# A change to a kernel

A Trainium2 kernel in raw Bass. Each change is traced through the code before it is run; then its result is given, and at the end why.

## The inputs

From the reference program:

~~~python
kernel_name = 'mk_conv_seq_d4_conv_nhwc512_r4_7338f1'
~~~

The reference program's inputs, by name, type and shape:

~~~text
x: float32 [8, 32, 32, 128]
L0_conv_gn_scale: float32 [128]
L0_conv_gn_bias: float32 [128]
L0_conv_w_qkv: float32 [128, 384]
L0_conv_w_out: float32 [128, 128]
L0_conv_b_out: float32 [128]
L1_conv_t: float32 [8]
L1_conv_gn_scale: float32 [128]
L1_conv_gn_bias: float32 [128]
L1_conv_w_qkv: float32 [128, 384]
L1_conv_b_qkv: float32 [384]
L1_conv_w_out: float32 [128, 128]
L1_conv_b_out: float32 [128]
L2_conv_ln_g: float32 [128]
L2_conv_ln_b: float32 [128]
L2_conv_Wq: float32 [128, 128]
L2_conv_bq: float32 [128]
L2_conv_Wk: float32 [128, 128]
L2_conv_bk: float32 [128]
L2_conv_Wv: float32 [128, 128]
L2_conv_bv: float32 [128]
L2_conv_Wp: float32 [128, 128]
L2_conv_bp: float32 [128]
L3_conv_gamma: float32 [128]
L3_conv_beta: float32 [128]
L3_conv_wq: float32 [128, 128]
L3_conv_bq: float32 [128]
L3_conv_wk: float32 [128, 128]
L3_conv_bk: float32 [128]
L3_conv_wv: float32 [128, 128]
L3_conv_bv: float32 [128]
L3_conv_wp: float32 [128, 128]
L3_conv_bp: float32 [128]
~~~

## The kernel

This version passes the check below. Parts that the changes do not touch are left out, as marked.

~~~python
from contextlib import ExitStack
import numpy as np
import concourse.bass as bass
from concourse import mybir
P = 128
IMAGES, TOKENS, CHANNELS = 8, 1024, 128
PAIR = 2
STAGES = 8
NEXT = STAGES
HEAD_STAGES = 4
HEADS, HD = 8, 16
GROUP = 4
KT = TOKENS // P
HALF = TOKENS // 2
# ... lines 15 to 22 stand in the diff
FULL_SCALE = float(CHANNELS) ** -0.5
GN_EPS, LN_EPS = 1e-5, 1e-3
# ... lines 25 to 34 left out
LN_STAGES = [4, 5]
NO_BANK = ("stats", "apply", "ln")
def layer_of(s):
    return s % STAGES // 2
def projections(s):
    return [(n, s) for n in ("k0", "k1", "q0", "q1", "v0", "v1")]
def head_chunks():
    at = {}
    def put(slot, *names):
        at.setdefault(slot, []).extend(names)
    put(2, ("in0", 1))
    put(3, ("in1", 1))
    for s in range(HEAD_STAGES):
# ... lines 48 to 54 left out
        else:
            for i, n in zip((5, 6, 7, 8, 9), ("turn0", "turn1", "ln", "back0", "back1")):
                put(a + i, (n, s + 1))
# ... lines 58 to 100 stand in the diff
    FIRST = [("in0", NEXT), ("in1", NEXT), ("stats", NEXT), ("gn1", NEXT), ("gn2", NEXT),
             ("apply", NEXT), *projections(NEXT)]
    def __init__(self, main, then):
        self.main, self.then = main, then
        self.heads, self.fulls, self.tiles = head_chunks(), full_chunks(then), tile_slots()
        self.order = []
# ... lines 107 to 171 stand in the diff
def attention_blocks(nc, x, weights, vectors, v_bias, averages, out):
    with ExitStack() as ctx:
# ... lines 174 to 184 left out
        qbias = sb("qbias", [P, 4])
# ... lines 186 to 191 left out
        hT = sb("hT", [P, PAIR, TOKENS])
        xtok = sb("xtok", [P, KT, CHANNELS])
        q32 = sb("q32", [P, PAIR, TOKENS])
        k32 = sb("k32", [P, PAIR, TOKENS])
        q_parts = sb("q_parts", [P, 3, 2, HALF], BF16)
        k_parts = sb("k_parts", [P, 3, 2, HALF], BF16)
        rest = sb("rest", [P, HALF])
# ... lines 199 to 203 left out
        o_turn = sb("o_turn", [P, 2, HALF // 32, 32])
        o_scale = sb("o_scale", [P, 2, HALF // 32, 32])
# ... lines 206 to 210 left out
        stats = sb("stats", [P, KT, nc.vector.BN_STATS_DIM])
# ... lines 212 to 217 left out
        gscale = sb("gscale", [P, 1])
        gshift = sb("gshift", [P, 2])
        neg_max1 = sb("neg_max1", [P, 4])
        sum1 = sb("sum1", [P, 4])
        inv1 = sb("inv1", [P, 4])
        qs = q_stack[:, :].rearrange("p (i a h t) -> p i a h t", i=PAIR, a=2, h=HEADS)
        ks = k_stack[:, :].rearrange("p (i a h t) -> p i a h t", i=PAIR, a=2, h=HEADS)
        p_full = probs[:, 0, :, :].rearrange("p (n a) k -> p n (a k)", n=2)
        pT_full = [q_stack[:, HEADS * TOKENS:].bitcast(F32).rearrange("p (k q) -> p k q", k=QT),
                   probs[:, 1:3, :, :].rearrange("p n (m a) k -> p (n m) (a k)", m=2)]
        ident = avg[:, 2 * P:3 * P]
        group_avg = {0: avg[:, 0:P], 1: avg[:, P:2 * P], 3: avg[:, P:2 * P]}
        def w_of(layer, n):
            return w[:, (3 * layer + n) * P:(3 * layer + n + 1) * P]
        def w_out(layer, g=0):
            n = 12 + (2 * layer + g if layer < 2 else 2 + layer)
            return w[:, n * P:(n + 1) * P]
        def vec_of(layer, n):
            return vec[:, 5 * layer + n:5 * layer + n + 1]
        pairs = psum("pairs", [P, 2, 2, HALF])
        outs = psum("outs", [P, HALF])
        work = psum("work", [P, WORK_BANKS, HALF])
        scratch = {n: nc.dram_tensor(f"{n}_scratch", [3, 2 * HEADS, HD, HALF], BF16, kind="Internal").ap()
# ... lines 241 to 245 left out
        bank_read = sem("bank_read")
# ... lines 247 to 257 left out
        shift_in = sem("shift_in")
        pair_full = sem("pair_full")
        exp_done = sem("exp_done")
        pv_done = sem("pv_done")
        o_turned = sem("o_turned")
# ... lines 263 to 267 left out
        f_exp = sem("f_exp")
        f_inv = sem("f_inv")
        f_norm = sem("f_norm")
        f_turned = sem("f_turned")
        f_copied = [sem("f_copied_lo"), sem("f_copied_hi")]
        f_pv = sem("f_pv")
        f_out = sem("f_out")
        y_stored = sem("y_stored")
        def run(plan, loads, stores):
            use = plan.use
            main, then = plan.main, plan.then
# ... lines 279 to 282 left out
            def x_of(s):
                return x_next[:, :] if s == NEXT else xT[:, s % 2, :]
            def tiles_of(half):
# ... lines 286 to 293 stand in the diff
                    def load_images():
                        for i, image in enumerate(loads):
                            sp.dma_start(xin[:, i, :, :], image).then_inc(image_loaded, 16)
                    def stack(s):
                        n_th = plan.head_stages.index(s)
                        for i, (n, parts) in enumerate((("k", k_parts), ("q", q_parts))):
                            sp.wait_ge(split, 12 * n_th + 6 * (i + 1))
                            for j in range(3):
                                to = scratch[n][j].rearrange("(a h) r t -> (h r) a t", a=2)
# ... lines 303 to 310 left out
                    def shift(r):
                        first = GROUP * (r // 2 % 2)
                        sp.wait_ge(bank_read, use["shift", r] + 1)
                        for j in range(SHIFT):
                            row = qs[STACK + j:STACK + j + 1, r // 4 % 2, r % 2, first:first + GROUP, :]
                            sp.dma_start(row.rearrange("o h (n q) -> o (h n) q", n=QT),
                                         shift_parts[:, j, :]).then_inc(shift_in, 16)
                    def store(i, image):
                        sp.wait_ge(bank_read, use["turned1", STAGES - PAIR + i] + 1)
                        sp.dma_start(image, result_of(i)).then_inc(y_stored, 16)
                    if not main:
                        load_images()
                        sp.dma_start(avg[:, :], averages).then_inc(setup_loads, 16)
                        sp.dma_start(vec[:, :], vectors).then_inc(setup_loads, 16)
# ... lines 325 to 346 stand in the diff
                def _(pool):
                    def inverse_root(s):
                        n = KT if s in LN_STAGES else 1
                        if s in LN_STAGES:
                            pool.wait_ge(ln_step, LN_STEPS * LN_STAGES.index(s) + 3)
                        else:
                            pool.wait_ge(bank_read, use["gn2", s] + 1)
# ... lines 354 to 366 stand in the diff
                        pool.wait_ge(split, done + 2)
                        nc.gpsimd.tensor_tensor(parts[:, 2, t, :], rest[:, :], parts[:, 1, t, :],
# ... lines 369 to 381 left out
                    for s in range(HEAD_STAGES):
# ... lines 383 to 389 left out
                        if s + 1 == HEAD_STAGES:
                            scale_outputs(4 * s)
# ... lines 392 to 402 stand in the diff
                    def chunk(name, s):
                        kind, half, layer = kind_of(name), half_of(name), layer_of(s)
                        if kind not in ("in", "turn", "back", "q", "k", "shift", "turned"):
                            return
                        cols = slice(HALF * half, HALF * (half + 1))
                        bank = bank_of(name, s)
                        by_token = bank.rearrange("p (j c) -> p j c", c=CHANNELS)
                        if kind == "shift" and s > plan.rounds[0]:
                            act.wait_ge(shift_in, 32 * plan.rounds.index(s))
                        act.wait_ge(bank_full, use[name, s] + 1)
                        if kind == "in":
                            nc.scalar.copy(x_of(s)[:, cols], bank).then_inc(bank_read, 1)
                        elif kind == "turn":
                            nc.scalar.copy(xtok[:, tiles_of(half), :], by_token).then_inc(bank_read, 1)
                        elif kind == "back":
                            nc.scalar.activation(hT[:, s % 2, cols], bank, ACT.Identity,
# ... lines 419 to 429 stand in the diff
                                                            bias=bias, scale=scale)
                            last.then_inc(bank_read, 1)
                        elif kind == "shift":
                            nc.scalar.copy(shift_parts[:, 0, :], bank[0:TILES // 2, 0:P]
                                           ).then_inc(shift_hi, 1)
                        elif kind == "turned":
                            nc.scalar.copy(result_of(s)[:, tiles_of(half), :], by_token
                                           ).then_inc(bank_read, 1)
                    def exp(u, n):
# ... lines 439 to 442 left out
                        nc.scalar.activation(probs[:, u % PROB_RING, 2 * n:2 * n + 2, :],
                                             pairs[:, t % 2, :, :], ACT.Exp, scale=HEAD_SCALE
                                             ).then_inc(exp_done, 1)
# ... lines 446 to 458 stand in the diff
                        act.wait_ge(qbias_ready, 4)
                        for kind, key in plan.order:
                            if kind == "chunk":
                                chunk(*key)
                        return
                    for slot in range(SLOTS):
                        exp(slot, 0)
# ... lines 466 to 497 stand in the diff
                        kind, half, layer = kind_of(name), half_of(name), layer_of(s)
                        cols = slice(HALF * half, HALF * (half + 1))
                        if s in plan.gn_stages:
                            step0 = GN_STEPS * plan.gn_stages.index(s)
                        if kind == "stats":
                            source = ("in1", s) if s in (1, NEXT) else ("out1", s - 2)
                            dve.wait_ge(bank_read, use[source] + 1)
# ... lines 505 to 524 left out
                        elif kind == "apply":
                            dve.wait_ge(rstd_ready, plan.stages.index(s) + 1)
                            nc.vector.tensor_tensor(gscale[:, :], rstd[:, 0:1], vec_of(layer, 0),
                                                    ALU.mult).then_inc(gn_step, 1)
                            dve.wait_ge(gn_step, step0 + 6)
                            nc.vector.tensor_tensor(gshift[:, 0:1], gmean[:, :], gscale[:, :], ALU.mult
                                                    ).then_inc(gn_step, 1)
                            dve.wait_ge(gn_step, step0 + 7)
# ... lines 533 to 539 stand in the diff
                            step0 = LN_STEPS * LN_STAGES.index(s)
                            dve.wait_ge(bank_read, use["turn1", s] + 1)
                            for j in range(KT):
                                last = nc.vector.bn_stats(stats[:, j, :], xtok[:, j, :])
                            last.then_inc(ln_step, 1)
                            dve.wait_ge(ln_step, step0 + 1)
                            for j in range(KT):
                                last = nc.vector.bn_aggr(mv[:, j, :], stats[:, j, :])
# ... lines 548 to 599 left out
                    def turn_outputs(r):
                        dve.wait_ge(pv_done, KT * (r + 1))
                        if r >= 2:
                            dve.wait_ge(o_scaled, r - 1)
                        nc.vector.transpose(o_turn[:, r % 2, :, :].rearrange("p b c -> p (b c)"),
                                            outs[:, :]).then_inc(o_turned, 1)
                        dve.wait_ge(o_turned, r + 1)
                        nc.vector.reciprocal(o_inv[:, r % 2, :], o_turn[:, r % 2, :, HD]
                                             ).then_inc(o_inverse, 1)
                    def turn_back(r):
                        half = slice(HALF * (r % 2), HALF * (r % 2 + 1))
                        dve.wait_ge(o_scaled, r + 1)
                        nc.vector.transpose(oT[:, r // 2 % 2, half],
                                            o_scale[:, r % 2, :, :].rearrange("p b c -> p (b c)")
                                            ).then_inc(o_ready, 1)
                    def full_max(n):
                        dve.wait_ge(f_scores, n + 1)
# ... lines 617 to 622 stand in the diff
                        nc.vector.memset(k_stack[STACK:STACK + SHIFT, :].bitcast(F32), TWO_ONES)
                        dve.wait_ge(setup_loads, 64)
                        for layer in range(4):
                            scale = 1.0 if layer < 2 else FULL_SCALE
                            nc.vector.tensor_scalar(qbias[:, layer:layer + 1], vec_of(layer, 2), scale,
                                                    None, ALU.mult).then_inc(qbias_ready, 1)
# ... lines 629 to 634 left out
                    for slot in range(SLOTS):
# ... lines 636 to 638 left out
                        if r >= 0 and slot % KT == (7 if r % 4 < 2 else 3):
                            turn_back(r)
                        for t in plan.tiles.get(slot, []):
# ... lines 642 to 688 stand in the diff
                        kind, half, layer = kind_of(name), half_of(name), layer_of(s)
                        if kind in NO_BANK:
                            return
                        cols = slice(HALF * half, HALF * (half + 1))
                        bank = bank_of(name, s)
                        wait_for_bank(("chunk", (name, s)))
                        if use[name, s] >= 1:
                            pe.wait_ge(bank_read, use[name, s])
# ... lines 697 to 702 left out
                        elif kind == "gn1":
                            pe.wait_ge(gn_step, GN_STEPS * plan.gn_stages.index(s) + 3)
                            last = nc.tensor.matmul(bank[:, 0:1], group_avg[layer], mv[:, 0, 0:1],
                                                    start=True, stop=True)
                        elif kind == "gn2":
                            pe.wait_ge(gn_step, GN_STEPS * plan.gn_stages.index(s) + 5)
                            last = nc.tensor.matmul(bank[:, 0:1], group_avg[layer], var_in[:, :],
                                                    start=True, stop=True)
                        elif kind in ("q", "k"):
# ... lines 712 to 723 stand in the diff
                            last = nc.tensor.transpose(bank[0:TILES // 2, 0:P], neg_max[:, s % 2, :],
                                                       ident)
                        elif kind == "out":
                            if s < HEAD_STAGES:
                                pe.wait_ge(o_ready, 4 * s + 2 + half + 1)
                                for g in range(2):
                                    last = nc.tensor.matmul(bank, w_out(layer, g), oT[:, g, cols],
                                                            start=g == 0, stop=g == 1)
                            else:
                                pe.wait_ge(f_out, 2 * (s - HEAD_STAGES) + half + 1)
                                last = nc.tensor.matmul(bank, w_out(layer), oT[:, 0, cols],
                                                        start=True, stop=True)
                        elif kind in ("turn", "turned"):
                            pe.wait_ge(bank_read, use["out1", s - 2 if kind == "turn" else s] + 1)
                            for j in range(QT):
                                t = QT * half + j
                                last = nc.tensor.transpose(bank[:, P * j:P * (j + 1)],
                                                           xT[:, s % 2, P * t:P * (t + 1)], ident)
                        elif kind == "back":
                            pe.wait_ge(ln_step, LN_STEPS * (LN_STAGES.index(s) + 1))
                            for j in range(QT):
                                last = nc.tensor.transpose(bank[:, P * j:P * (j + 1)],
                                                           xtok[:, QT * half + j, :], ident)
                        last.then_inc(bank_full, 1)
                    def score_tile(r, n):
                        i, head = r // 4 % 2, GROUP * (r // 2 % 2) + n // KT
                        t, keys = n // 2 % QT, n % 2
                        if n == 0 and r % 4 == 0:
                            stage = r // 4 if r < ROUNDS else NEXT
                            for name in "kq":
                                pe.wait_ge(stacked[name], 96 * (plan.head_stages.index(stage) + 1))
                        wait_for_bank(("tile", (r, n)))
                        nc.tensor.matmul(work[:, plan.bank["tile", (r, n)], :],
                                         qs[0:STACK, i, r % 2, head, P * t:P * (t + 1)],
                                         ks[0:STACK, i, keys, head, :],
# ... lines 759 to 766 stand in the diff
                            head = GROUP * (r // 2 % 2) + 2 * n + h
                            last = nc.tensor.matmul(
# ... lines 769 to 772 left out
                        last.then_inc(pair_full, 1)
                    def values(u):
                        r, key = u // KT, u % KT
                        pe.wait_ge(exp_done, 2 * (u + 1))
                        if key == 0 and r > 0:
                            pe.wait_ge(o_turned, r)
                        for h in range(GROUP):
                            last = nc.tensor.matmul(outs[2 * HD * h:2 * HD * (h + 1), :],
                                                    v_heads[:, r // 4 % 2, key,
                                                            GROUP * (r // 2 % 2) + h, :],
# ... lines 783 to 793 stand in the diff
                                                    q32[:, s % 2, P * t:P * (t + 1)],
# ... lines 795 to 805 stand in the diff
                        m = s - HEAD_STAGES
                        if k == 0:
                            copied = KT * m + (half + 1) * QT
# ... lines 809 to 815 stand in the diff
                                                start=k == 0, stop=k == KT - 1)
                        if k == KT - 1:
                            last.then_inc(f_pv, 1)
                    def do(kind, key):
                        if kind == "chunk":
                            chunk(*key)
                        elif kind == "tile":
                            score_tile(*key)
                        elif kind == "pair":
# ... lines 825 to 864 stand in the diff
        def images(tensor, first):
            return [image_at(tensor, first + i) for i in range(PAIR)]
        run(Plan(main=False, then=True), images(x, 0), [])
        with nc.Fori(0, IMAGES // PAIR - 1) as step:
            run(Plan(main=True, then=True), images(x, step * PAIR + PAIR), images(out, step * PAIR))
        run(Plan(main=True, then=False), [], images(out, IMAGES - PAIR))
# ... lines 871 to 912 left out
~~~

## The check

Each version is built for the chip and then run in the instruction-level simulator with its race detector on. The run must end, and the outputs must be finite and agree with the reference within bounds. A version can fail by a data race, a semaphore race, a deadlock, NaN or inf, wrong values, a read of memory that it has not written, or a refusal by the build. The simulator fills memory that was never written with NaN and refuses most reads of bytes that still belong to an earlier tile.

## Change 1, to the kernel above

~~~diff
--- before.py
+++ after.py
@@ -15,8 +15,10 @@
 QT = KT // 2
 ROUNDS = 4 * HEAD_STAGES
 SLOTS = KT * ROUNDS
+FULL_TILES = KT * (STAGES - HEAD_STAGES)
 TILES = GROUP * KT
 AHEAD = 3
+FIRST_ROUNDS = 2
 PROB_RING = 3
 WORK_BANKS = 3
 HEAD_SCALE = float(HD) ** -0.5
@@ -58,43 +60,51 @@
         for i, n in enumerate(projections(s + 1)):
             put(a + 9 + i, n)
     put(SLOTS - 4, ("out0", HEAD_STAGES - 1))
-    for r in range(1, ROUNDS):
-        put(KT * (r - 1) + (5 if r > 1 else 6), ("shift", r))
+    for r in range(FIRST_ROUNDS, ROUNDS):
+        put(KT * (r - 1) + 5, ("shift", r))
     return at
 def full_chunks(then):
     at = {}
     def put(s, t, *names):
         at.setdefault((s, t), []).extend(names)
     for s in range(HEAD_STAGES, STAGES):
-        if s > HEAD_STAGES:
-            put(s, 0, ("out0", s - 1))
-        put(s, 1 if s > HEAD_STAGES else 0, ("out1", s - 1))
         n = s + 1
-        if n in LN_STAGES:
+        if s == HEAD_STAGES:
+            put(s, 0.5, ("out1", s - 1))
             put(s, 1, ("turn0", n), ("turn1", n))
             put(s, 2, ("ln", n))
-            put(s, 3, ("back0", n), ("back1", n))
-        elif n < STAGES:
-            put(s, 2, ("stats", n), ("gn1", n))
-            put(s, 3, ("gn2", n), ("apply", n))
+            put(s, 3, ("back0", n))
+            put(s, 3.5, ("back1", n))
+        else:
+            put(s, 0, ("out0", s - 1))
+            put(s, 3, ("out1", s - 1))
+            if n < STAGES:
+                put(s, 3.5, ("stats", n))
+                put(s, 4, ("gn1", n))
+                put(s, 4.5, ("gn2", n))
+                put(s, 4.5, ("apply", n))
         if n < STAGES:
-            for i, c in enumerate(projections(n)):
-                put(s, 4 + i // 2, c)
+            for c, t in zip(projections(n), (5, 5, 5.5, 5.5, 6.5, 7.5)):
+                put(s, t, c)
     if then:
-        put(STAGES - 2, 6, ("in0", NEXT))
-        put(STAGES - 2, 7, ("in1", NEXT))
-        put(STAGES - 1, 0, ("stats", NEXT), ("gn1", NEXT))
-        put(STAGES - 1, 1, ("gn2", NEXT), ("apply", NEXT))
-        for i, c in enumerate(projections(NEXT)):
-            put(STAGES - 1, 2 + i // 2, c)
-    put(STAGES - 1, 5, ("turned0", STAGES - 2))
-    put(STAGES - 1, 6, ("turned1", STAGES - 2))
+        put(HEAD_STAGES, 6, ("in0", NEXT))
+        put(HEAD_STAGES, 7, ("in1", NEXT))
+        s = HEAD_STAGES + 1
+        put(s, 0, ("stats", NEXT))
+        put(s, 0.5, ("gn1", NEXT))
+        put(s, 1, ("gn2", NEXT), ("apply", NEXT))
+        for c, t in zip(projections(NEXT), (1.5, 2, 2, 2.5, 6, 7)):
+            put(s, t, c)
+        put(STAGES - 1, 5.5, ("shift", ROUNDS))
+    put(STAGES - 1, 4.5, ("turned0", STAGES - 2))
+    put(STAGES - 1, 5, ("turned1", STAGES - 2))
     return at
 def tile_slots():
     at = {}
-    for r in range(1, ROUNDS):
+    for r in range(FIRST_ROUNDS, ROUNDS):
         for n in range(TILES):
-            slot = KT * (r - 1) - AHEAD + n // GROUP if r > 1 else 6 * n // TILES
+            slot = KT * (r - 1) - AHEAD
+            slot = slot + n // GROUP if r > FIRST_ROUNDS else (slot + KT) * n // TILES
             at.setdefault(slot, []).append((r, n))
     return at
 class Plan:
@@ -107,65 +117,78 @@
         if main:
             for slot in range(SLOTS):
                 self.order += self.slot(slot)
-            for s in range(HEAD_STAGES, STAGES):
-                for t in range(KT):
-                    self.order.append(("turn", KT * (s - HEAD_STAGES) + t))
-                    self.order += [("chunk", c) for c in self.fulls.get((s, t), [])]
-            self.order += self.tail()
+            self.full_order = self.one_head()
+            self.order += self.full_order
         else:
             self.order += [("chunk", c) for c in self.FIRST]
-            self.order += [("tile", (ROUNDS, n)) for n in range(TILES)]
-            self.order.append(("chunk", ("shift", ROUNDS)))
-        self.stages = (list(range(1, STAGES)) if main else []) + [NEXT] * then
+            for r in self.next_rounds():
+                self.order += [("tile", (r, n)) for n in range(TILES)]
+                self.order.append(("chunk", ("shift", r)))
+        self.stages = (list(range(1, STAGES)) if main else [])
+        if then:
+            self.stages.insert(LN_STAGES[-1], NEXT)
         self.gn_stages = [s for s in self.stages if s not in LN_STAGES]
         self.head_stages = [s for s in self.stages if s < HEAD_STAGES or s == NEXT]
-        self.rounds = (list(range(1, ROUNDS)) if main else []) + [ROUNDS] * then
-        self.bank, self.before, self.use, held, turn = {}, {}, {}, {}, 0
+        self.rounds = (list(range(FIRST_ROUNDS, ROUNDS)) if main else []) + self.next_rounds()
+        self.bank, self.before, self.use, held, n = {}, {}, {}, {}, 0
         for item in self.order:
             kind, key = item
-            if kind == "chunk" and key[0] in NO_BANK or kind in ("pair", "values"):
+            if kind == "chunk" and key[0] in NO_BANK or kind not in ("chunk", "tile", "turn"):
                 continue
-            if kind == "turn":
-                banks = [0, 1]
-            elif not main or self.in_rounds(item):
-                banks = [turn % WORK_BANKS]
-                turn += 1
-            elif kind == "tile":
-                banks = [key[1] % 2]
-            else:
-                banks = [2]
-            self.bank[item] = banks[0]
-            self.before[item] = [held[b] for b in banks if b in held]
-            for b in banks:
-                held[b] = item
+            bank = n % WORK_BANKS
+            n += 1
+            self.bank[item], self.before[item] = bank, held.get(bank)
+            held[bank] = item
             if kind == "chunk":
                 self.use[key] = len(self.use)
-    def in_rounds(self, item):
-        kind, key = item
-        if kind == "tile":
-            return key[0] < ROUNDS
-        return any(key in c for c in self.heads.values())
+    def next_rounds(self):
+        return [ROUNDS + r for r in range(FIRST_ROUNDS)] if self.then else []
     def slot(self, slot):
         tiles = [("tile", t) for t in self.tiles.get(slot, [])]
         chunks = [("chunk", c) for c in self.heads.get(slot, [])]
         return [("pair", 2 * slot), *tiles[0:2], ("pair", 2 * slot + 1), *tiles[2:3],
                 ("values", slot - 1), *tiles[3:], *chunks]
-    def tail(self):
-        chunks = [("chunk", (n, STAGES - 1)) for n in ("out0", "out1", "turned0", "turned1")]
-        tiles = [("tile", (ROUNDS, n)) for n in range(TILES)] if self.then else []
-        order = []
-        for half in range(2):
-            for k in range(KT):
-                order += [("values", ("last", half, k)), *tiles[:1]]
-                tiles = tiles[1:]
-            if half == 1:
-                order.append(chunks[0])
-        for c in chunks[1:]:
-            order += [*tiles[:5], c]
-            tiles = tiles[5:]
-        order += tiles
-        if self.then:
-            order.append(("chunk", ("shift", ROUNDS)))
+    def one_head(self):
+        order = [("values", SLOTS - 1), ("outputs", ROUNDS - 1), ("scores", 0), ("back", ROUNDS - 1), ("scores", 1),
+                 ("norm", 0)]
+        tiles = [("tile", (r, n)) for r in self.next_rounds() for n in range(TILES)]
+        tiles_from = KT * 2 + 2
+        def take(n):
+            taken = tiles[:n]
+            del tiles[:n]
+            return taken
+        for n in range(FULL_TILES):
+            s, t = HEAD_STAGES + n // KT, n % KT
+            share = -(-len(tiles) // (FULL_TILES + 2 - n)) if n >= tiles_from else 0
+            order += [("turn", (n, 0)), ("turn", (n, 1))]
+            if n + 1 < FULL_TILES:
+                order.append(("norm", n + 1))
+            order += take(share // 4)
+            if n + 2 < FULL_TILES:
+                order.append(("scores", n + 2))
+            order += [("chunk", c) for c in self.fulls.get((s, t), [])]
+            if t >= QT:
+                steps = [(s, 0, 2 * (t - QT) + k) for k in range(2)]
+            elif s > HEAD_STAGES:
+                steps = [(s - 1, 1, k) for k in range(3 * t, min(3 * t + 3, KT))]
+            else:
+                steps = []
+            left = share - share // 4
+            for i, step in enumerate(steps):
+                order += [("value", step), *take(left // 3)]
+            order += [("chunk", c) for c in self.fulls.get((s, t + 0.5), [])]
+            if steps:
+                order += take(left - len(steps) * (left // 3))
+        s = STAGES - 1
+        order.append(("chunk", ("out0", s)))
+        for k in range(KT):
+            order += [("value", (s, 1, k)), *take(1)]
+            if k == 2:
+                order.append(("chunk", ("turned0", s)))
+        order += take(len(tiles))
+        order += [("chunk", ("out1", s))]
+        order += [("chunk", ("shift", r)) for r in self.next_rounds()[1:]]
+        order += [("chunk", ("turned1", s))]
         return order
     def tile_ordinal(self, r, n):
         return TILES * self.rounds.index(r) + n
@@ -286,8 +309,14 @@
                 return slice(QT * half, QT * (half + 1))
             def result_of(s):
                 return xtok[:, :, :] if s % 2 == 0 else hT[:, 1, :].rearrange("p (j c) -> p j c", j=KT)
-            def bank_of(name, s):
-                return work[:, plan.bank["chunk", (name, s)], :]
+            def h_of(s):
+                return xtok[:, :, :].rearrange("p j c -> p (j c)") if s == NEXT else hT[:, s % 2, :]
+            def whole_of(n, s):
+                if s == NEXT:
+                    return {"q": o_turn, "k": o_scale}[n][:, :, :, :].rearrange("p a b c -> p (a b c)")
+                return {"q": q32, "k": k32}[n][:, s % 2, :]
+            def bank_of(*chunk):
+                return work[:, plan.bank["chunk", chunk], :]
             with nc.Block() as block:
                 @block.sync
                 def _(sp):
@@ -325,22 +354,24 @@
                         sp.dma_start(w[:, :], weights).then_inc(setup_loads, 16)
                         sp.dma_start(vb[:, :, :], v_bias.partition_broadcast(P)).then_inc(setup_loads, 16)
                         stack(NEXT)
-                        shift(ROUNDS)
+                        for r in plan.rounds:
+                            shift(r)
                         sp.wait_ge(shift_in, 32 * len(plan.rounds))
                         return
                     if then:
                         sp.wait_ge(bank_read, use["in1", 1] + 1)
                         load_images()
-                    for r in range(1, ROUNDS):
+                    for r in range(FIRST_ROUNDS, ROUNDS):
                         if r % 4 == 3 and r // 4 + 1 < HEAD_STAGES:
                             stack(r // 4 + 1)
                         shift(r)
                     if then:
                         stack(NEXT)
-                    for i, image in enumerate(stores):
-                        store(i, image)
+                    store(0, stores[0])
+                    for r in plan.next_rounds():
+                        shift(r)
+                    store(1, stores[1])
                     if then:
-                        shift(ROUNDS)
                         sp.wait_ge(shift_in, 32 * len(plan.rounds))
                     sp.wait_ge(y_stored, 16 * PAIR)
                 @block.gpsimd
@@ -354,13 +385,13 @@
                         nc.gpsimd.tensor_tensor(rstd[:, 0:n], var_eps[:, 0:n], minus_half[:, 0:n],
                                                 ALU.pow).then_inc(rstd_ready, 1)
                     def split_half(s, name):
-                        whole, parts = (k32, k_parts) if name[0] == "k" else (q32, q_parts)
+                        whole, parts = whole_of(name[0], s), k_parts if name[0] == "k" else q_parts
                         t = half_of(name)
                         done = 12 * plan.head_stages.index(s) + 3 * ["k0", "k1", "q0", "q1"].index(name)
                         pool.wait_ge(bank_read, use[name, s] + 1)
                         if done:
                             pool.wait_ge(split, done)
-                        nc.gpsimd.tensor_tensor(rest[:, :], whole[:, s % 2, HALF * t:HALF * (t + 1)],
+                        nc.gpsimd.tensor_tensor(rest[:, :], whole[:, HALF * t:HALF * (t + 1)],
                                                 parts[:, 0, t, :], ALU.subtract).then_inc(split, 1)
                         pool.wait_ge(split, done + 1)
                         nc.gpsimd.tensor_copy(parts[:, 1, t, :], rest[:, :]).then_inc(split, 1)
@@ -392,11 +423,9 @@
                         scale_outputs(4 * s + 1)
                         scale_outputs(4 * s + 2)
                     scale_outputs(ROUNDS - 1)
-                    for s in range(HEAD_STAGES + 1, STAGES):
+                    for s in plan.stages[HEAD_STAGES:]:
                         inverse_root(s)
-                    if then:
-                        inverse_root(NEXT)
-                        for n, _ in projections(NEXT)[:4]:
+                        for n, _ in projections(NEXT)[:4] if s == NEXT else ():
                             split_half(NEXT, n)
                 @block.scalar
                 def _(act):
@@ -419,11 +448,11 @@
                                                  bias=vec_of(layer, 1), scale=vec_of(layer, 0)
                                                  ).then_inc(bank_read, 1)
                         elif kind in ("q", "k"):
-                            to, parts, bias, scale = (k32, k_parts, vec_of(layer, 3), 1.0)
+                            parts, bias, scale = k_parts, vec_of(layer, 3), 1.0
                             if kind == "q":
-                                to, parts, bias = q32, q_parts, qbias[:, layer:layer + 1]
+                                parts, bias = q_parts, qbias[:, layer:layer + 1]
                                 scale = 1.0 if layer < 2 else FULL_SCALE
-                            last = nc.scalar.activation(to[:, s % 2, cols], bank, ACT.Identity,
+                            last = nc.scalar.activation(whole_of(kind, s)[:, cols], bank, ACT.Identity,
                                                         bias=bias, scale=scale)
                             if s in plan.head_stages:
                                 last = nc.scalar.activation(parts[:, 0, half, :], bank, ACT.Identity,
@@ -446,13 +475,21 @@
                     def full_exp(n):
                         act.wait_ge(f_max, n + 1)
                         if n >= 2:
-                            act.wait_ge(f_turned, n - 1)
+                            act.wait_ge(f_turned, 2 * (n - 1))
                         nc.scalar.activation(p_full[:, n % 2, :],
                                              pairs[:, n % 2, :, :].rearrange("p a k -> p (a k)"), ACT.Exp,
                                              bias=neg_max1[:, n % 4:n % 4 + 1],
                                              accum_out=sum1[:, n % 4:n % 4 + 1]).then_inc(f_exp, 1)
-                    def full_out(m, half):
-                        act.wait_ge(f_pv, 2 * m + half + 1)
+                    def full_copy(n):
+                        act.wait_ge(f_turned, 2 * n + 1)
+                        m, t = n // KT, n % KT
+                        if m >= 1 and t % QT == 0:
+                            act.wait_ge(f_pv, 2 * m - 1 + t // QT)
+                        nc.scalar.copy(pT_full[0][:, :, P * t:P * (t + 1)],
+                                       work[:, plan.bank["turn", (n, 0)], :].rearrange(
+                                           "p (k q) -> p k q", q=P)).then_inc(f_copied[0], 1)
+                    def full_out(s, half):
+                        act.wait_ge(f_pv, 2 * (s - HEAD_STAGES) + half + 1)
                         nc.scalar.copy(oT[:, 0, HALF * half:HALF * (half + 1)], outs[:, :]
                                        ).then_inc(f_out, 1)
                     if not main:
@@ -466,32 +503,15 @@
                         exp(slot, 1)
                         for c in plan.heads.get(slot, []):
                             chunk(*c)
-                    full_exp(0)
-                    full_exp(1)
-                    for m, s in enumerate(range(HEAD_STAGES, STAGES)):
-                        for t in range(KT):
-                            n = KT * m + t
-                            if t == 6 and s + 1 < STAGES:
-                                full_out(m, 0)
-                            act.wait_ge(f_turned, n + 1)
-                            if t == 0 and m >= 1:
-                                act.wait_ge(f_pv, 2 * m)
-                            nc.scalar.copy(pT_full[0][:, :, P * t:P * (t + 1)],
-                                           work[:, 0, :].rearrange("p (k q) -> p k q", q=P)
-                                           ).then_inc(f_copied[0], 1)
-                            if t + 2 < KT:
-                                full_exp(n + 2)
-                            for c in plan.fulls.get((s, t), []):
-                                chunk(*c)
-                        if s + 1 < STAGES:
-                            full_exp(KT * (m + 1))
-                            full_out(m, 1)
-                            full_exp(KT * (m + 1) + 1)
-                    for kind, key in plan.tail():
+                    for kind, key in plan.full_order:
                         if kind == "chunk":
                             chunk(*key)
-                        elif kind == "values" and key[2] == KT - 1:
-                            full_out(STAGES - 1 - HEAD_STAGES, key[1])
+                        elif kind == "scores":
+                            full_exp(key)
+                        elif kind == "turn" and key[1] == 0:
+                            full_copy(key[0])
+                        elif kind == "value" and key[2] == KT - 1:
+                            full_out(key[0], key[1])
                 @block.vector
                 def _(dve):
                     def chunk(name, s):
@@ -533,7 +553,7 @@
                             nc.vector.tensor_tensor(gshift[:, 1:2], vec_of(layer, 1), gshift[:, 0:1],
                                                     ALU.subtract).then_inc(gn_step, 1)
                             dve.wait_ge(gn_step, step0 + 8)
-                            nc.vector.tensor_scalar(hT[:, s % 2, :], x_of(s), gscale[:, :],
+                            nc.vector.tensor_scalar(h_of(s), x_of(s), gscale[:, :],
                                                     gshift[:, 1:2], ALU.mult, ALU.add
                                                     ).then_inc(h_ready, 1)
                         elif kind == "ln":
@@ -617,6 +637,22 @@
                         nc.vector.tensor_reduce(neg_max1[:, n % 4:n % 4 + 1],
                                                 pairs[:, n % 2, :, :].rearrange("p a k -> p (a k)"),
                                                 AX_X, ALU.max, negate=True).then_inc(f_max, 1)
+                    def full_normalise(n):
+                        dve.wait_ge(f_exp, n + 1)
+                        nc.vector.reciprocal(inv1[:, n % 4:n % 4 + 1], sum1[:, n % 4:n % 4 + 1]
+                                             ).then_inc(f_inv, 1)
+                        dve.wait_ge(f_inv, n + 1)
+                        nc.vector.tensor_scalar(p_full[:, n % 2, :], p_full[:, n % 2, :],
+                                                inv1[:, n % 4:n % 4 + 1], None, ALU.mult
+                                                ).then_inc(f_norm, 1)
+                    def full_copy(n):
+                        dve.wait_ge(f_turned, 2 * n + 2)
+                        m, t = n // KT, n % KT
+                        if m >= 1 and t % QT == 0:
+                            dve.wait_ge(f_pv, 2 * m - 1 + t // QT)
+                        nc.vector.tensor_copy(pT_full[1][:, :, P * t:P * (t + 1)],
+                                              work[:, plan.bank["turn", (n, 1)], :].rearrange(
+                                                  "p (k q) -> p k q", q=P)).then_inc(f_copied[1], 1)
                     if not main:
                         nc.vector.memset(minus_half[:, :], -0.5)
                         nc.vector.memset(v_heads[:, :, :, :, HD:2 * HD], 1.0)
@@ -642,47 +678,30 @@
                             tile_maximum(*t)
                         for c in plan.heads.get(slot, []):
                             chunk(*c)
-                    turn_outputs(ROUNDS - 1)
-                    full_max(0)
-                    turn_back(ROUNDS - 1)
-                    full_max(1)
-                    for m, s in enumerate(range(HEAD_STAGES, STAGES)):
-                        for t in range(KT):
-                            n = KT * m + t
-                            dve.wait_ge(f_exp, n + 1)
-                            nc.vector.reciprocal(inv1[:, n % 4:n % 4 + 1], sum1[:, n % 4:n % 4 + 1]
-                                                 ).then_inc(f_inv, 1)
-                            dve.wait_ge(f_inv, n + 1)
-                            nc.vector.tensor_scalar(p_full[:, n % 2, :], p_full[:, n % 2, :],
-                                                    inv1[:, n % 4:n % 4 + 1], None, ALU.mult
-                                                    ).then_inc(f_norm, 1)
-                            if t + 2 < KT:
-                                full_max(n + 2)
-                            dve.wait_ge(f_turned, n + 1)
-                            if t == 0 and m >= 1:
-                                dve.wait_ge(f_pv, 2 * m)
-                            nc.vector.tensor_copy(pT_full[1][:, :, P * t:P * (t + 1)],
-                                                  work[:, 1, :].rearrange("p (k q) -> p k q", q=P)
-                                                  ).then_inc(f_copied[1], 1)
-                            for c in plan.fulls.get((s, t), []):
-                                chunk(*c)
-                        if s + 1 < STAGES:
-                            full_max(KT * (m + 1))
-                            full_max(KT * (m + 1) + 1)
-                    for kind, key in plan.tail():
+                    for kind, key in plan.full_order:
                         if kind == "chunk":
                             chunk(*key)
                         elif kind == "tile":
                             tile_maximum(*key)
+                        elif kind == "scores":
+                            full_max(key)
+                        elif kind == "norm":
+                            full_normalise(key)
+                        elif kind == "turn" and key[1] == 1:
+                            full_copy(key[0])
+                        elif kind == "outputs":
+                            turn_outputs(key)
+                        elif kind == "back":
+                            turn_back(key)
                 @block.tensor
                 def _(pe):
                     def wait_for_bank(item):
-                        for kind, key in plan.before[item]:
+                        if plan.before[item] is not None:
+                            kind, key = plan.before[item]
                             if kind == "tile":
                                 pe.wait_ge(tile_max, plan.tile_ordinal(*key) + 1)
                             elif kind == "turn":
-                                pe.wait_ge(f_copied[0], key + 1)
-                                pe.wait_ge(f_copied[1], key + 1)
+                                pe.wait_ge(f_copied[key[1]], key[0] + 1)
                             elif item[0] != "chunk":
                                 pe.wait_ge(bank_read, use[key] + 1)
                     def chunk(name, s):
@@ -712,12 +731,12 @@
                             if s in plan.gn_stages:
                                 pe.wait_ge(h_ready, plan.gn_stages.index(s) + 1)
                             last = nc.tensor.matmul(bank, w_of(layer, "qk".index(kind)),
-                                                    hT[:, s % 2, cols], start=True, stop=True)
+                                                    h_of(s)[:, cols], start=True, stop=True)
                         elif kind == "v":
                             for j in range(QT):
                                 t = QT * half + j
                                 last = nc.tensor.matmul(bank[:, P * j:P * (j + 1)],
-                                                        hT[:, s % 2, P * t:P * (t + 1)], w_of(layer, 2),
+                                                        h_of(s)[:, P * t:P * (t + 1)], w_of(layer, 2),
                                                         start=True, stop=True)
                         elif kind == "shift":
                             pe.wait_ge(max_ready, plan.rounds.index(s) + 1)
@@ -759,8 +778,8 @@
                                          start=True, stop=True).then_inc(tile_full, 1)
                     def pair(u, n):
                         t, r, key = 2 * u + n, u // KT, u % KT
-                        if key == 0 and n == 0 and r >= 1:
-                            pe.wait_ge(shift_in, 32 * r)
+                        if key == 0 and n == 0 and r >= FIRST_ROUNDS:
+                            pe.wait_ge(shift_in, 32 * (plan.rounds.index(r) + 1))
                         if t >= 2:
                             pe.wait_ge(exp_done, t - 1)
                         for h in range(2):
@@ -783,11 +802,13 @@
                                                     probs[:, u % PROB_RING, h, :],
                                                     start=key == 0, stop=key == KT - 1)
                         last.then_inc(pv_done, 1)
-                    def full_scores(s, t):
-                        n = KT * (s - HEAD_STAGES) + t
+                    def full_scores(n):
+                        s, t = HEAD_STAGES + n // KT, n % KT
                         if t == 0:
                             pe.wait_ge(bank_read, use["q1", s] + 1)
-                        if n >= 2:
+                        if n < 2:
+                            pe.wait_ge(exp_done, 2 * SLOTS - 1 + n)
+                        else:
                             pe.wait_ge(f_exp, n - 1)
                         for half in range(2):
                             last = nc.tensor.matmul(pairs[:, n % 2, half, :],
@@ -795,11 +816,13 @@
                                                     k32[:, s % 2, HALF * half:HALF * (half + 1)],
                                                     start=True, stop=True)
                         last.then_inc(f_scores, 1)
-                    def full_turn(n):
+                    def full_turn(n, half):
                         pe.wait_ge(f_norm, n + 1)
-                        wait_for_bank(("turn", n))
-                        for k in range(KT):
-                            last = nc.tensor.transpose(work[:, k // QT, P * (k % QT):P * (k % QT + 1)],
+                        wait_for_bank(("turn", (n, half)))
+                        for j in range(QT):
+                            k = QT * half + j
+                            last = nc.tensor.transpose(work[:, plan.bank["turn", (n, half)],
+                                                            P * j:P * (j + 1)],
                                                        p_full[:, n % 2, P * k:P * (k + 1)], ident)
                         last.then_inc(f_turned, 1)
                     def full_value(s, half, k):
@@ -809,7 +832,9 @@
                             pe.wait_ge(f_copied[0], copied)
                             pe.wait_ge(f_copied[1], copied)
                             pe.wait_ge(bank_read, use["v1", s] + 1)
-                            if 2 * m + half >= 1:
+                            if 2 * m + half == 0:
+                                pe.wait_ge(o_turned, ROUNDS)
+                            else:
                                 pe.wait_ge(f_out, 2 * m + half)
                         last = nc.tensor.matmul(outs[:, :], v_full[:, s % 2, k, :],
                                                 pT_full[k // QT][:, k % QT, HALF * half:HALF * (half + 1)],
@@ -825,40 +850,16 @@
                             pair(key // 2, key % 2)
                         elif kind == "values" and key != -1:
                             values(key)
+                        elif kind == "scores":
+                            full_scores(key)
+                        elif kind == "turn":
+                            full_turn(*key)
+                        elif kind == "value":
+                            full_value(*key)
                     if not main:
                         pe.wait_ge(setup_loads, 64)
-                        for kind, key in plan.order:
-                            do(kind, key)
-                        return
-                    for slot in range(SLOTS):
-                        for kind, key in plan.slot(slot):
-                            do(kind, key)
-                    values(SLOTS - 1)
-                    pe.wait_ge(exp_done, 2 * SLOTS)
-                    full_scores(HEAD_STAGES, 0)
-                    full_scores(HEAD_STAGES, 1)
-                    for s in range(HEAD_STAGES, STAGES):
-                        for t in range(KT):
-                            full_turn(KT * (s - HEAD_STAGES) + t)
-                            if t + 2 < KT:
-                                full_scores(s, t + 2)
-                            for c in plan.fulls.get((s, t), []):
-                                chunk(*c)
-                            if t == 5 and s + 1 < STAGES:
-                                if s == HEAD_STAGES:
-                                    pe.wait_ge(o_turned, ROUNDS)
-                                for k in range(KT):
-                                    full_value(s, 0, k)
-                        if s + 1 < STAGES:
-                            full_scores(s + 1, 0)
-                            for k in range(KT):
-                                full_value(s, 1, k)
-                            full_scores(s + 1, 1)
-                    for kind, key in plan.tail():
-                        if kind == "values":
-                            full_value(STAGES - 1, key[1], key[2])
-                        else:
-                            do(kind, key)
+                    for kind, key in plan.order:
+                        do(kind, key)
             nc.all_engine_barrier(sems_to_clear=range(loop_sems[0].num, loop_sems[-1].num + 1))
         def image_at(tensor, n):
             return tensor[bass.ds(n, 1)].rearrange("o (p j) c -> (o p) j c", j=KT)
~~~

### Trace

1. The diff, hunk by hunk.
 - Constants: `FULL_TILES` = 8*4 = 32, `FIRST_ROUNDS` = 2.
 - Chunk tables: shifts start at round 2, the full-stage chunks move to half steps, and NEXT's chunks move from stages 6 and 7 to stages 4 and 5. `tile_slots` starts at round 2.
 - `Plan`: one merged `full_order`, NEXT inserted in `stages`, rounds 16 and 17 prepared ahead, one rotation over 3 work banks.
 - Views: `h_of` (xtok for NEXT), `whole_of` (o_turn, o_scale for NEXT), `bank_of(*chunk)`.
 - SP: `shift` for two rounds, with stores interleaved.
 - Pool: the split source, and NEXT placed inside the loop.
 - ACT: q/k destination, `f_turned` now counted twice per tile, `full_copy`, and one loop over `full_order`.
 - DVE: `apply` destination, `full_normalise`, `full_copy`, and one loop over `full_order`.
 - PE: bank waits, `full_scores(n)`, half turns, single values, and one loop over `plan.order`.

2. Rounds in the head phase. `rounds` is 2..15, then 16 and 17. Round 2's tiles take slot 13*n//32, that is 0..12, and its shift is at slot 13. Round 3's tiles run over slots 13..20 with the shift at 21. The pair wait `32 * (plan.rounds.index(r) + 1)` asks 32 for round 2, whose shift is the first on SP. Rounds 0 and 1 were shifted in the previous run, whose SP ends with `sp.wait_ge(shift_in, 32 * len(plan.rounds))`. Closed.

3. Stage lists. With `then`, `stages` is [1,2,3,4,5,8,6,7]; `gn_stages` is [1,2,3,8,6,7]. The chunks follow that order: NEXT's stats at (5,0), stage 6's at (5,3.5), stage 7's at (6,3.5). Pool takes `plan.stages[HEAD_STAGES:]` = [5,8,6,7], matching `rstd_ready` by index. Closed.

4. Does NEXT's use of xtok overwrite live data? Stage 5's `back1` reads it at (4,3.5) on PE, and `apply` for NEXT writes it at (5,1). PE issues gn1 and gn2 in between; the Trainium skill states that matmuls complete in program order, and DVE reaches `apply` through gn2 and `rstd_ready`. NEXT's v chunks read xtok at (5,6) and (5,7), before `turned0` of stage 6 at (7,4.5). Closed.

5. Does NEXT's k or q collide in o_scale or o_turn? The last user of o_scale is `("back", 15)`, which increments `o_ready`. PE waits for that in out1 of stage 3 at (4,0.5), long before ACT writes k0 at (5,1.5). Pool's read of o_turn precedes `o_scaled`, which `turn_back` awaits. Each tensor holds 2*16*32 = 1024 fp32 per partition, the size needed.

6. Full-phase counters. `full_scores(0)` waits `exp_done` 255 and `full_scores(1)` waits 256, the last exps on the two pair buffers. `full_exp(n)` waits `f_turned` 2*(n-1): for n=2 that is 2, both halves of tile 0, the last reader of p_full slot 0. `full_copy` at stage m, t=0 waits `f_pv` 2m-1, half 0 of the former stage; at t=4 it waits 2m. The values of half 1 run at t=0..2 of the next stage, so both waits look back. `full_value(4,0,0)` asks `f_copied` 4 at t=4: tiles 0..3. Closed.

7. Tiles ahead. The first are taken at n=18, 4 of 64. The t=3 trips (n=19, 27) have no value steps and take only 1 each; the remainder is 32 after n=25, so round 16 is complete before its shift at (7,5.5), n=29. After n=31, 8 remain, taken one each in the last loop. The shift of round 17 comes after them. Closed.

8. The end of `one_head`. The order appended is:
 `order.append(("chunk", ("out0", s)))` with s = 7; then values k=0,1,2 of (7,1); then
 `if k == 2:` / `order.append(("chunk", ("turned0", s)))`; then values 3..7; then `order += [("chunk", ("out1", s))]`; then shift 17; then `turned1`.
 Are every chunk's waits satisfied by something earlier? For `out0` of stage 7, `f_out` must be 7: ACT's copy after value (7,0,7) supplies it. For `turned0` the PE branch is unchanged:
 `elif kind in ("turn", "turned"):` / `pe.wait_ge(bank_read, use["out1", s - 2 if kind == "turn" else s] + 1)`.
 The kind is "turned" and s = 7, so the key is ("out1", 7).

9. Numbers for that wait. `use` is numbered along `order` by `self.use[key] = len(self.use)`. Let `turned0` of stage 7 have number U. Only values and tiles stand between it and `out1` of stage 7, so that has U+1. Before issuing `turned0`, PE must see `bank_read` at U+2.
 Chunks 0..U-1 are the only bank users issued so far. The chunk entry `pe.wait_ge(bank_read, use[name, s])` and the uses `use[...] + 1` fix one increment per chunk, so the count can reach only U. The two missing increments belong to `turned0` itself and to `out1`, both behind the waiting instruction on PE's queue.

10. Can another engine supply them? ACT's `turned` branch first does `act.wait_ge(bank_full, use[name, s] + 1)`, and the matching `last.then_inc(bank_full, 1)` is PE's own, after the blocked wait. The reader of `out1` lies in left-out lines, but its matmul is after the wait on PE. Nothing on PE can pass the wait, so the cycle is closed by the order alone.
 In the old tail, the chunk list was out0, out1, turned0, turned1, which put `out1` first. Stage 6 is still sound: `out1` of 6 is at (7,3), `turned0` at (7,4.5).

11. Remaining places. The set-up run has no full phase; its order is FIRST, tiles 16, shift 16, tiles 17, shift 17, and SP's loop over `plan.rounds` matches. ACT's second shift waits `shift_in` 32, from SP's shift of 16. On SP, `store(0)` waits for `turned1` of stage 6 and precedes the shift of 16; both events come before the blocked point. `store(1)` then never finds `turned1` of stage 7.
 Bank waits: a turn now waits only the `f_copied` of its half, and a tile waits `bank_read` or `tile_max` of the item three back in rotation, all earlier in the order.

12. Weighing. The buffer moves of NEXT into xtok, o_turn and o_scale are ordered by the printed waits, and the tile schedule fits. The cycle in step 9 holds on every schedule and in every run with `main`, first in the first trip of the loop. The forecast is that the set-up run completes, then PE stops for ever at `turned0` of stage 7, with ACT, DVE and SP waiting behind it: a deadlock.

Verdict before the run: it deadlocks (chance of passing: 3 in 100).

### Result

The version deadlocked.

~~~text
DeadlockException: Deadlock detected!
simulate(): machine quiescent with 50 timeline(s) still parked — deadlock:
  core 0 I-1861: parked on SemWait { wait: SyncWait { sync_type: semaphore, id: 103, ant_name: Some("bank_full"), wait_mode: sem_ge_imm, wait_value: Some(105), wait_reg: None }, receive_overhead_ns: 8 }
  core 0 I-3588: parked on SemWait { wait: SyncWait { sync_type: semaphore, id: 114, ant_name: Some("tile_full"), wait_mode: sem_ge_imm, wait_value: Some(508), wait_reg: None }, receive_overhead_ns: 7 }
  core 0 I-704: parked on SemWait { wait: SyncWait { sync_type: semaphore, id: 104, ant_name: Some("bank_read"), wait_mode: sem_ge_imm, wait_value: Some(107), wait_reg: None }, receive_overhead_ns: 0 }
[cut]
~~~

## Trying a fix

Steps 8 to 10 found it. Counting places `out0` of stage 7 at 103, `turned0` at 104, `out1` at 105. ACT's `bank_full` 105 is `turned0`; DVE's `tile_full` 508 is the next tile; SP's `bank_read` 107 is `("shift", 17)`. PE's own line, for 106, is cut. Repair: wait for the half transposed.

~~~diff
--- before.py
+++ after.py
@@ -754,5 +754,6 @@
                                                         start=True, stop=True)
                         elif kind in ("turn", "turned"):
-                            pe.wait_ge(bank_read, use["out1", s - 2 if kind == "turn" else s] + 1)
+                            source = ("out1", s - 2) if kind == "turn" else (f"out{half}", s)
+                            pe.wait_ge(bank_read, use[source] + 1)
                             for j in range(QT):
                                 t = QT * half + j
~~~

`turned0` transposes only columns 0 to 511 of `xT`, and its wait becomes `bank_read` 104, supplied by the reader of `out0`. PE then reaches the values, `out1`, the shift and `turned1`, which still waits for `out1`. The risk is the left-out reader of `out`: it likely writes only its own half, since a bank holds 512 columns. ACT's write of `hT` follows the last projections through `bank_full`. A fault hidden by the early stop remains possible. Chance of passing: 85 in 100.

The patched version passed the check.

The run confirms that the shorter wait ends the deadlock in the simulator; the patched version was not run on a chip. The patch cures the fault and keeps `turned0` early among the values, giving up nothing of the change; `turned1` still waits for `out1`. The count in "Counting places" rests partly on the left-out head lines, but the messages bear it out. By the printed order 507 tiles stand before `turned0` of stage 7 and the 508th after it, so DVE's 508 puts PE at that chunk; ACT's 105 then gives it the number 104, with `out0` at 103 and `out1` at 105. The forecast also guessed at the reader of `out`.

## Why change 1 failed

A wait can end only if its count can be reached by increments that do not depend on anything behind it on the same in-order queue. The old tail put `out1` before both turned chunks, so the same PE line was harmless there. The Trainium skill's page on debugging hangs lists unsatisfiable semaphore waits among the causes, so a chip would hang too (not run).

The trace in hindsight. The forecast was right, and steps 8 to 10 decided it. Step 9 misstates one thing: "are the only bank users issued so far"; tiles and turns take banks too, though only chunks count in `use`. Step 11 says a tile waits "`bank_read` or `tile_max`"; it can also wait `f_copied`, as when a turn held the bank at n=20. The same step says a turn "now waits only the `f_copied` of its half", which is false: it waits for whatever held its bank last, which may be a chunk, a tile or the other half, as turn (2, 0) waits for the copy of turn (1, 1). None of these slips touches the finding. The patched version settles the doubts over xtok, o_turn and o_scale for the simulator only.

To carry over. When chunks on one in-order queue are interleaved differently, recheck each unchanged wait that names another chunk: the chunk whose count it awaits must still be issued earlier on that queue.
